# A change to a kernel

A Trainium2 kernel in raw Bass. Each change is traced through the code before it is run; then its result is given, and at the end why.

## The inputs

From the reference program:

~~~python
kernel_name = 'mk_seq_preln_d1_jaxref_r8_1aa4ef'
_drawn_inputs = setup_inputs
def setup_inputs(seed: int=0):
    np.random.seed(seed)
    _w = jnp.asarray
    def _L0_attn_setup():
        import jax, jax.numpy as jnp
        import numpy as np
        B, S, D = (2, 256, 256)
        N_HEADS, N_KV_HEADS = (16, 4)
        HEAD_DIM = D // N_HEADS
        def _apply_rope(xh, positions):
            Dh = xh.shape[-1]
            half = Dh // 2
            freqs = 1.0 / 10000.0 ** (jnp.arange(half, dtype=jnp.float32) / half)
            angles = positions[:, None].astype(jnp.float32) * freqs[None, :]
            cos, sin = (jnp.cos(angles), jnp.sin(angles))
            xp = xh.reshape(*xh.shape[:-1], half, 2)
            x0, x1 = (xp[..., 0], xp[..., 1])
            r0 = x0 * cos - x1 * sin
            r1 = x0 * sin + x1 * cos
            return jnp.stack([r0, r1], axis=-1).reshape(xh.shape)
        key = jax.random.key(seed)
        ks = jax.random.split(key, 5)
        x = jax.random.normal(ks[0], (B, S, D), dtype=jnp.float32)
        W_q = jax.random.normal(ks[1], (D, D), dtype=jnp.float32) * 0.02
        W_k = jax.random.normal(ks[2], (D, N_KV_HEADS * HEAD_DIM), dtype=jnp.float32) * 0.02
        W_v = jax.random.normal(ks[3], (D, N_KV_HEADS * HEAD_DIM), dtype=jnp.float32) * 0.02
        W_o = jax.random.normal(ks[4], (D, D), dtype=jnp.float32) * 0.02
        return {'x': x, 'W_q': W_q, 'W_k': W_k, 'W_v': W_v, 'W_o': W_o}
    _L0_attn_in = _L0_attn_setup()
    def _L0_ffn_setup():
        import jax, jax.numpy as jnp
        import numpy as np
        D_MODEL = 256
        HIDDEN = int(2 * D_MODEL * 4 / 3)
        def ternary_quant(w):
            s = jnp.mean(jnp.abs(w))
            q = jnp.clip(jnp.round(w / s), -1.0, 1.0) * s
            return w + jax.lax.stop_gradient(q - w)
        key = jax.random.key(seed)
        k0, k1, k2, k3 = jax.random.split(key, 4)
        x = jax.random.normal(k0, (4, 512, D_MODEL), dtype=jnp.float32)
        std_in = 1.0 / np.sqrt(D_MODEL)
        std_h = 1.0 / np.sqrt(HIDDEN)
        w1 = jax.random.uniform(k1, (HIDDEN, D_MODEL), jnp.float32, -std_in, std_in)
        w3 = jax.random.uniform(k2, (HIDDEN, D_MODEL), jnp.float32, -std_in, std_in)
        w2 = jax.random.uniform(k3, (D_MODEL, HIDDEN), jnp.float32, -std_h, std_h)
        return {'x': x, 'w1': w1, 'w3': w3, 'w2': w2}
    _L0_ffn_in = _L0_ffn_setup()
    _d = {'L0_attn_x': _L0_attn_in['x'], 'L0_attn_W_q': _L0_attn_in['W_q'], 'L0_attn_W_k': _L0_attn_in['W_k'], 'L0_attn_W_v': _L0_attn_in['W_v'], 'L0_attn_W_o': _L0_attn_in['W_o'], 'L0_ffn_w1': _L0_ffn_in['w1'], 'L0_ffn_w3': _L0_ffn_in['w3'], 'L0_ffn_w2': _L0_ffn_in['w2']}
    _x0 = _d['L0_attn_x']
    _d['L0_attn_x'] = jax.random.normal(jax.random.fold_in(jax.random.key(seed), 1), (4, 256, 256), dtype=_x0.dtype)
    del _x0
    return _d
def setup_inputs(seed=0):
    import zlib
    import numpy as np
    out = dict(_drawn_inputs(seed))
    spreads = {}
    factors = {'L0_attn_W_q': 8.0,
     'L0_attn_W_k': 8.0,
     'L0_attn_W_v': 8.0,
     'L0_attn_W_o': 8.0,
     'L0_ffn_w1': 6.838,
     'L0_ffn_w3': 6.662,
     'L0_ffn_w2': 6.673}
    for name, (base, spread) in spreads.items():
        noise = np.random.default_rng([zlib.crc32(name.encode()), seed]).standard_normal(out[name].shape)
        drawn = base * np.exp(spread * noise) if base else spread * noise
        out[name] = jnp.asarray(drawn.astype(out[name].dtype))
    for name, factor in factors.items():
        out[name] = (out[name] * factor).astype(out[name].dtype)
    return out
~~~

## The kernel

This version passes the check below. Parts that the changes do not touch are left out, as marked.

~~~python
from contextlib import ExitStack
import numpy as np
import concourse.bass as bass
from concourse import mybir
F32 = mybir.dt.float32
BF16 = mybir.dt.bfloat16
F16 = mybir.dt.float16
ALU = mybir.AluOpType
ACT = mybir.ActivationFunctionType
AX = mybir.AxisListType
P = 128
NB, S, D = 4, 256, 256
NT = NB * S // P
HD, NKV, REP = 16, 4, 4
NH = NKV * REP
NQK = NH + NKV
QKV = D + 2 * NKV * HD
KC = D // P
HID = int(2 * D * 4 / 3)
CH = 6
HC = 114
HP = CH * HC
LAST = HID - (CH - 1) * HC
# ... lines 24 to 31 stand in the diff
    ctx = ExitStack()
    with ctx:
        def sb(name, shape, dt=F32):
            return ctx.enter_context(nc.sbuf_tensor(name, shape, dt))
        def sem(name):
            return ctx.enter_context(nc.semaphore(name))
        x_sb = sb("x_sb", [P, NT, D])
        x1 = sb("x1", [P, NT, D])
        wqkv_sb = sb("wqkv_sb", [P, KC, QKV])
        wo_sb = sb("wo_sb", [P, KC, D])
        cst = sb("cst", [P, P + 4 * HD])
        id32 = cst[:, 0:P]
        cos = cst[:, P:P + 2 * HD].rearrange("p (q d) -> p q d", q=2)
        sin = cst[:, P + 2 * HD:P + 4 * HD].rearrange("p (q d) -> p q d", q=2)
        idb = sb("idb", [P, P], BF16)
        idh = sb("idh", [P, P], F16)
        ones = sb("ones", [P, P])
# ... lines 49 to 52 left out
        hn = sb("hn", [P, NT, D])
# ... lines 54 to 70 left out
        oT = sb("oT", [P, 2, KC, P])
        st2 = sb("st2", [P, NT, 6])
        mv2 = sb("mv2", [P, NT, 2])
        rs2 = sb("rs2", [P, NT, 2])
        h2 = sb("h2", [P, 2, D])
        h2T = sb("h2T", [P, 2, KC, NB * S], F16)
        w1n = sb("w1n", [HC, CH, D])
        w3n = sb("w3n", [HC, CH, D])
# ... lines 79 to 84 stand in the diff
        thr = sb("thr", [P, 3])
        nthr = sb("nthr", [P, 3])
        sgate = sb("sgate", [P, 1])
        sout = sb("sout", [P, 2])
# ... lines 89 to 99 stand in the diff
        in_x = [sem(f"in_x{b}") for b in range(NB)]
# ... lines 101 to 107 stand in the diff
        p0k_ready, p1k_ready = sem("p0k_ready"), sem("p1k_ready")
        p0_ready, r1_ready, p1_ready, parts_ready = sem("p0_ready"), sem("r1_ready"), sem("p1_ready"), sem("parts_ready")
        stack_psum, stack_act, stack_dve = sem("stack_psum"), sem("stack_act"), sem("stack_dve")
        max_psum, max_done, nms_ready = sem("max_psum"), sem("max_done"), sem("nms_ready")
        nmT_psum, nmT_ready, mrows = sem("nmT_psum"), sem("nmT_ready"), sem("mrows")
        score_psum, exp_done, pv_done = sem("score_psum"), sem("exp_done"), sem("pv_done")
        ot_ready, o_psum, on_ready = sem("ot_ready"), sem("o_psum"), sem("on_ready")
        oT_psum, oT_ready, wo_psum, x1_ready = sem("oT_psum"), sem("oT_ready"), sem("wo_psum"), sem("x1_ready")
# ... lines 116 to 124 stand in the diff
            def load_x(b):
                sp.dma_start(x_sb[:, 2 * b:2 * b + 2, :],
                             x[b].rearrange("(t p) d -> p t d", p=P)).then_inc(in_x[b], 16)
            load_x(0)
            sp.dma_start(cst[:, :], consts).then_inc(in_cst, 16)
            for i, w in enumerate(wqkv):
                n0 = (0, D, D + NKV * HD)[i]
                sp.dma_start(wqkv_sb[:, :, n0:n0 + w.shape[1]],
# ... lines 133 to 137 left out
            for i, (w, wn) in enumerate(((w1, w1n), (w3, w3n))):
                sp.dma_start(wn[:, 0:CH - 1, :],
                             w[0:(CH - 1) * HC, :].rearrange("(c p) d -> p c d", p=HC)).then_inc(in_w[i], 16)
                sp.dma_start(wn[0:LAST, CH - 1, :], w[(CH - 1) * HC:HID, :]).then_inc(in_w[i], 16)
            sp.dma_start(w2n[:, :, 0:HID], w2.rearrange("(k p) h -> p k h", p=P)).then_inc(in_w[2], 16)
            def max_rows(b):
                sp.wait_ge(nmT_ready, b + 1)
                for m in range(MROW):
                    sp.dma_start(qs[SLOT + m:SLOT + m + 1, b % 2, :, :],
# ... lines 147 to 157 stand in the diff
                                              (vst[:, :, :, HD:HD + 1], 1.0),
                                              (ks[SLOT:SLOT + MROW, :, :, :], 1.0), (ones[:, :], 1.0))):
                nc.gpsimd.memset(dst, value).then_inc(pool_init, 1)
                pool.wait_ge(pool_init, n + 1)
            steps = [0]
            def chain(ins):
                steps[0] += 1
                ins.then_inc(pool_step, 1)
                pool.wait_ge(pool_step, steps[0])
# ... lines 167 to 173 left out
            def rsqrt2(b):
                pool.wait_ge(var2, b + 1)
                rsqrt(rs2, mv2, b).then_inc(rstd2, 1)
            def split(t):
# ... lines 178 to 187 left out
                nc.gpsimd.tensor_tensor(heads(r1), heads(rq), part[:, i, :, 1, :], ALU.subtract).then_inc(r1_ready, 1)
# ... lines 189 to 192 left out
                nc.gpsimd.tensor_tensor(k[:, :, 2, :], heads(r1)[:, NH:NQK], k[:, :, 4, :], ALU.subtract
                                        ).then_inc(parts_ready, 1)
# ... lines 195 to 200 stand in the diff
            split(1)
            rsqrt1(2)
# ... lines 203 to 205 left out
            for b in range(NB):
                if b >= 1:
                    rsqrt2(b - 1)
# ... lines 209 to 215 stand in the diff
            nc.scalar.activation(idb[:, :], id32, ACT.Copy).then_inc(idents, 1)
            nc.scalar.activation(idh[:, :], id32, ACT.Copy).then_inc(idents, 1)
            def evac_hT(t):
                act.wait_ge(hT_psum, t + 1)
                nc.scalar.activation(hT[:, t % 2].rearrange("p k n -> p (k n)"), bank(2 + t % 2, D), ACT.Copy).then_inc(hT_ready, 1)
# ... lines 221 to 233 left out
            def split1(t):
                act.wait_ge(r1_ready, t + 1)
                src = r1[:, t % 4, 0:NH * HD].rearrange("p (h d) -> p h d", d=HD).unsqueeze(2)
                nc.scalar.activation(part[:, t % 4, 0:NH, 3:5, :], src.broadcast_to([P, NH, 2, HD]),
                                     ACT.Copy).then_inc(p1_ready, 1)
            def evac_q(b, i):
                act.wait_ge(stack_psum, 5 * b + i + 1)
                half, qt = i % 2, i // 2
                nc.scalar.activation(qs[0:SLOT, b % 2, 8 * half:8 * half + 8, qt * P:(qt + 1) * P],
                                     ps[0:SLOT, i, :].bitcast(BF16).rearrange("p (h n) -> p h n", n=P),
# ... lines 244 to 250 stand in the diff
                    act.wait_ge(o_psum, 2 * b)
                nc.scalar.activation(ot[:, 2 * half:2 * half + 2, :].rearrange("p k s -> p (k s)"),
                                     bank(6), ACT.Copy).then_inc(ot_ready, 1)
            def exps(b, v):
# ... lines 255 to 258 left out
                src = ps[:, 2 * (n % 2):2 * (n % 2) + 2, :].rearrange("p a s -> p (a s)")
                nc.scalar.activation(pt[:, n % 3].rearrange("p r s -> p (r s)"), src, ACT.Exp,
                                     scale=float(HD) ** -0.5).then_inc(exp_done, 1)
            def split_h2(b, qt):
# ... lines 263 to 283 stand in the diff
                evac_v(t)
                split0(t)
# ... lines 286 to 297 left out
            for b in range(NB):
                t = 2 * b + 4
                if t < NT:
                    evac_hT(t)
                    evac_hT(t + 1)
# ... lines 303 to 310 stand in the diff
                        if v == 1:
                            evac_v(t + 1)
# ... lines 313 to 316 left out
                            split0(t + 1)
                        if v == 5:
# ... lines 319 to 371 stand in the diff
                ins.then_inc(dve_step, 1)
                dve.wait_ge(dve_step, steps[0])
            def stats(src, st, mv, b, signal):
                for qt in range(2):
                    ins = nc.vector.bn_stats(st[:, 2 * b + qt, :], src[:, 2 * b + qt, :])
                    ins.then_inc(dve_step, 1)
                    steps[0] += 1
                dve.wait_ge(dve_step, steps[0])
                for qt in range(2):
                    last = nc.vector.bn_aggr(mv[:, 2 * b + qt, :], st[:, 2 * b + qt, :])
# ... lines 382 to 436 left out
            def normalise(b, qt):
# ... lines 438 to 440 left out
                o = bank(qt).rearrange("p (k r c) -> p k r c", k=NKV, r=REP)
                rd = rden[:, qt].rearrange("p (k r) -> p k r", k=NKV)
                chain(nc.vector.reciprocal(rd, o[:, :, :, HD]))
                nc.vector.tensor_tensor(on[:, qt].rearrange("p r k d -> p k r d"), o[:, :, :, 0:HD],
                                        rd.unsqueeze(3).broadcast_to([P, NKV, REP, HD]),
                                        ALU.mult).then_inc(on_ready, 1)
# ... lines 447 to 453 stand in the diff
                    t = 2 * b + qt
                    if b >= 1:
                        dve.wait_ge(h2T_psum, t - 1)
                    nc.vector.tensor_scalar(h2[:, qt, :], x1[:, t, :], mv2[:, t, 0:1], rs2[:, t, 1:2],
                                            ALU.subtract, ALU.mult).then_inc(h2_ready, 1)
            def split_h2(b, qt):
# ... lines 460 to 470 stand in the diff
                norm1(b)
            rope(0)
            rope(1)
            for b in range(2, NB):
                dve.wait_ge(in_x[b], 16)
                stats(x_sb, st1, mv1, b, var1)
# ... lines 477 to 491 left out
            for b in range(NB):
# ... lines 493 to 495 left out
                    normalise(b - 1, 1)
# ... lines 497 to 502 stand in the diff
                    layer_norm2_stats(b - 1)
                for v in range(8):
                    if b + 1 < NB:
                        row_max(b + 1, 2 * v)
# ... lines 507 to 515 stand in the diff
                if b + 2 < NB:
                    evac_q(b + 2, 1)
                    evac_q(b + 2, 3)
# ... lines 519 to 578 stand in the diff
                pe.wait_ge(normed1, t + 1)
# ... lines 580 to 583 left out
                for k in range(KC):
                    last = nc.tensor.transpose(bank(2 + t % 2)[:, k * P:(k + 1) * P], hn[:, t, k * P:(k + 1) * P], id32)
                last.then_inc(hT_psum, 1)
# ... lines 587 to 609 left out
            def stack_k(b):
# ... lines 611 to 616 left out
                last.then_inc(stack_psum, 1)
            def max_scores(b, w):
                qt, kv, rp = w // 8, (w // 2) % 4, w % 2
                n = 16 * b + w
                if w == 0:
                    pe.wait_ge(stack_act, 2 * b + 2)
                    pe.wait_ge(stack_dve, 3 * b + 3)
                if w == 0 and b >= 1:
# ... lines 625 to 630 stand in the diff
                    last = nc.tensor.matmul(bank(4 + w % 2)[:, r * S:(r + 1) * S],
                                            qs[0:SLOT, b % 2, (2 * rp + r) * NKV + kv, qt * P:(qt + 1) * P],
                                            ks[0:SLOT, b % 2, kv, :], start=True, stop=True)
                last.then_inc(max_psum, 1)
            def scores(b, v):
                n, kv, kt = 8 * b + v, v // 2, v % 2
                if v == 0:
                    pe.wait_ge(mrows, 16 * MROW * (b + 1))
                    pe.wait_ge(pool_init, 4)
                if v == 0:
                    pe.wait_ge(stack_act, 2 * min(b + 2, NB))
                    pe.wait_ge(stack_dve, 3 * min(b + 2, NB) - 1)
# ... lines 643 to 648 stand in the diff
                    last = nc.tensor.matmul(bank(2 * (n % 2) + h), ks[0:SLOT + MROW, b % 2, kv, kt * P:(kt + 1) * P],
                                            qs[0:SLOT + MROW, b % 2, 2 * h * NKV + kv:(2 * h + 1) * NKV + kv + 1:NKV, :],
                                            start=True, stop=True)
                last.then_inc(score_psum, 1)
            def pv(b, v):
                n, kv, kt = 8 * b + v, v // 2, v % 2
                pe.wait_ge(exp_done, n + 1)
                if v == 0:
# ... lines 657 to 662 stand in the diff
                    last = nc.tensor.matmul(ps[VW * r:VW * (r + 1), 6, (kv % 2) * S:(kv % 2 + 1) * S],
                                            vst[:, 2 * b + kt, kv, :], pt[:, n % 3, r, :],
                                            start=(kt == 0), stop=(kt == 1))
                last.then_inc(pv_done, 1)
            def tr_max(b):
                pe.wait_ge(nms_ready, b + 1)
                dst = ps[0:MROW * NH, 5, 0:S // 2].bitcast(BF16)
                for qt in range(2):
                    last = nc.tensor.transpose(dst[:, qt * P:(qt + 1) * P], nms[:, qt].rearrange("p m h -> p (m h)"), idb[:, :])
                last.then_inc(nmT_psum, 1)
            def tr_o(b, qt):
                if qt == 0:
                    pe.wait_ge(ot_ready, 2 * b + 2)
                    pe.wait_ge(stack_act, 2 * min(b + 3, NB))
                    pe.wait_ge(stack_dve, 3 * min(b + 3, NB) - 1)
                for kv in range(NKV):
                    last = nc.tensor.transpose(bank(qt)[:, kv * P:(kv + 1) * P], ot[:, kv, qt * P:(qt + 1) * P], id32)
                last.then_inc(o_psum, 1)
            def tr_on(b, qt):
                pe.wait_ge(on_ready, 2 * b + qt + 1)
                if b + 1 < NB:
                    pe.wait_ge(max_done, 16 * (b + 2))
# ... lines 685 to 705 stand in the diff
            project(1)
# ... lines 707 to 725 left out
            for b in range(NB):
# ... lines 727 to 730 left out
                if t < NT:
                    pe.wait_ge(stack_act, 2 * (b + 2))
                    pe.wait_ge(stack_dve, 3 * (b + 2) - 1)
# ... lines 734 to 738 left out
                if t < NT:
                    if b >= 1:
# ... lines 741 to 746 stand in the diff
                for v in range(8):
                    scores(b, v)
# ... lines 749 to 765 stand in the diff
                    for i in range(4):
                        stack_q(b + 2, i)
                    if b >= 1:
                        pe.wait_ge(h2lo, 2 * b)
                    else:
                        pe.wait_ge(v_ready, 6)
# ... lines 772 to 844 stand in the diff
    freq = (np.float32(1.0) / np.float32(10000.0) ** (np.arange(half, dtype=np.float32) / np.float32(half))).astype(np.float32)
    ang = np.arange(S, dtype=np.float32)[:, None] * freq[None, :]
    c, s = np.cos(ang).astype(np.float32), np.sin(ang).astype(np.float32)
    cos = np.repeat(c, 2, axis=1)
    sin = np.stack([-s, s], axis=-1).reshape(S, HD)
# ... lines 850 to 864 left out
~~~

## The check

Each version is built for the chip and then run in the instruction-level simulator with its race detector on. The run must end, and the outputs must be finite and agree with the reference within bounds. A version can fail by a data race, a semaphore race, a deadlock, NaN or inf, wrong values, a read of memory that it has not written, or a refusal by the build. The simulator fills memory that was never written with NaN and refuses most reads of bytes that still belong to an earlier tile.

## Change 1, to the kernel above

~~~diff
--- before.py
+++ after.py
@@ -24,8 +24,8 @@
 SLOT = 6 * HD
 MROW = 3
 EPS = 1e-5
-GT = 512
-NG = NB * S // GT
+UPS = (1, 2, 1, 2, 1, 2, 1, 2)
+NU = NB * CH
 W3SHIFT = 2.0 ** -6
 VW = 32
 def build(nc, x, wqkv, wo, w1, w3, w2, consts, out):
@@ -79,6 +79,7 @@
         w2n = sb("w2n", [P, KC, HP])
         tern = sb("tern", [P, 3, CH * D], F16)
         tpos = sb("tpos", [P, CH * D], F16)
+        tneg = sb("tneg", [P, CH * D], F16)
         wabs = sb("wabs", [P, CH * D], BF16)
         wsum = sb("wsum", [P, 3])
         scl = sb("scl", [P, 3])
@@ -89,11 +90,11 @@
         w1T = sb("w1T", [P, KC, HP], F16)
         w3T = sb("w3T", [P, KC, HP], F16)
         w2T = sb("w2T", [HC, CH, D], F16)
-        u = sb("u", [HC, 2, GT])
-        uv = sb("uv", [HC, 2, GT])
-        g = sb("g", [HC, 2, GT])
-        gT = sb("gT", [HC, 2, CH, GT], F16)
-        y = sb("y", [P, 2, D])
+        u = sb("u", [HC, 3, S])
+        uv = sb("uv", [HC, 3, S])
+        g = sb("g", [HC, 3, S])
+        gT = sb("gT", [HC, 2, NU, S], F16)
+        y = hn
         ps = ctx.enter_context(nc.psum_tensor("ps", [P, 8, 512], F32))
         def bank(i, n=512):
             return ps[:, i, 0:n]
@@ -101,7 +102,7 @@
         in_cst, in_wqkv, in_wo = sem("in_cst"), sem("in_wqkv"), sem("in_wo")
         in_w = [sem(f"in_w{i}") for i in range(3)]
         pool_init, dve_pad, idents = sem("pool_init"), sem("dve_pad"), sem("idents")
-        dve_step, pool_step, act_step = sem("dve_step"), sem("pool_step"), sem("act_step")
+        dve_step, pool_step = sem("dve_step"), sem("pool_step")
         var1, rstd1, normed1 = sem("var1"), sem("rstd1"), sem("normed1")
         hT_psum, hT_ready, qkv_psum = sem("hT_psum"), sem("hT_ready"), sem("qkv_psum")
         rope_prod, v_ready, roped = sem("rope_prod"), sem("v_ready"), sem("roped")
@@ -116,9 +117,19 @@
         var2, rstd2, h2_ready, h2T_psum = sem("var2"), sem("rstd2"), sem("h2_ready"), sem("h2T_psum")
         h2hi, h2lo = sem("h2hi"), sem("h2lo")
         wsum_ready, wtot_psum, scale_ready, tern_ready = sem("wsum_ready"), sem("wtot_psum"), sem("scale_ready"), sem("tern_ready")
-        wT_psum, wT_ready = sem("wT_psum"), sem("wT_ready")
+        wT_psum, wT_act, wT_dve = sem("wT_psum"), sem("wT_act"), sem("wT_dve")
         up_psum, tanh_done, g_ready, ghi, glo = sem("up_psum"), sem("tanh_done"), sem("g_ready"), sem("ghi"), sem("glo")
-        down_psum, y_ready, stored = sem("down_psum"), sem("y_ready"), [sem(f"stored{i}") for i in range(2)]
+        down_psum, y_ready, stored = sem("down_psum"), sem("y_ready"), sem("stored")
+        def proj_bank(b, qt):
+            return bank((6, 3)[qt] if b == NB - 1 else 4 + qt, D)
+        def up_bank(n):
+            return 4 + n % 2 if n < NU - CH else (4, 5, 1)[n % 3]
+        def down_bank(t):
+            return bank((7, 2, 7)[t // 2])[:, (t % 2) * D:(t % 2 + 1) * D] if t < NT - 2 else bank((2, 3)[t % 2], D)
+        def h2_bank(b, qt):
+            return bank(qt if b == NB - 1 else 7, D).rearrange("p (k n) -> p k n", k=KC)
+        def first_unit(v):
+            return sum(UPS[:v])
         block = ctx.enter_context(nc.Block())
         @block.sync
         def _(sp):
@@ -147,11 +158,13 @@
                                  nmT[m * NH:(m + 1) * NH, b % 2, :]).then_inc(mrows, 16)
             for b in range(NB):
                 max_rows(b)
-            for t in range(NT):
-                sp.wait_ge(y_ready, t + 1)
-                sp.dma_start(out[t // 2, (t % 2) * P:(t % 2 + 1) * P, :], y[:, t % 2, :]).then_inc(stored[t % 2], 16)
-            for i in range(2):
-                sp.wait_ge(stored[i], 16 * (NT // 2))
+            for b in range(NB - 1):
+                sp.wait_ge(y_ready, b + 1)
+                sp.dma_start(out[b].rearrange("(t p) d -> p t d", p=P), y[:, 2 * b:2 * b + 2, :]).then_inc(stored, 16)
+            for qt in range(2):
+                sp.wait_ge(y_ready, NB + qt)
+                sp.dma_start(out[NB - 1, qt * P:(qt + 1) * P, :], y[:, NT - 2 + qt, :]).then_inc(stored, 16)
+            sp.wait_ge(stored, 16 * (NB + 1))
         @block.gpsimd
         def _(pool):
             for n, (dst, value) in enumerate(((mhalf[:, :], -0.5), (vst[:, :, :, :], 0.0),
@@ -195,6 +208,20 @@
                 pool.wait_ge(p1_ready, t + 1)
                 nc.gpsimd.tensor_tensor(q[:, :, 5, :], heads(r1)[:, 0:NH], q[:, :, 4, :], ALU.subtract
                                         ).then_inc(parts_ready, 1)
+            def ternary(i):
+                if i == 0:
+                    pool.wait_ge(scale_ready, 3)
+                n, m = (HC, CH * D) if i < 2 else (P, KC * HP)
+                src = (w1n, w3n, w2n)[i][:, :, :].rearrange("p c d -> p (c d)")
+                chain(nc.gpsimd.tensor_scalar(tpos[0:n, 0:m], src, thr[0:n, i:i + 1], None, ALU.is_gt))
+                chain(nc.gpsimd.tensor_scalar(tneg[0:n, 0:m], src, nthr[0:n, i:i + 1], None, ALU.is_lt))
+                nc.gpsimd.tensor_tensor(tern[0:n, i, 0:m], tneg[0:n, 0:m], tpos[0:n, 0:m],
+                                        ALU.subtract).then_inc(tern_ready, 1)
+                pool.wait_ge(tern_ready, i + 1)
+            def gate_lo(n):
+                pool.wait_ge(ghi, n + 1)
+                nc.gpsimd.tensor_tensor(gT[:, 1, n, :], g[:, n % 3, :], gT[:, 0, n, :],
+                                        ALU.subtract).then_inc(glo, 1)
             rsqrt1(0)
             rsqrt1(1)
             split(0)
@@ -209,7 +236,12 @@
                 if b + 2 < NB:
                     split(2 * b + 4)
                     split(2 * b + 5)
-            rsqrt2(NB - 1)
+                if b < 3:
+                    ternary(b)
+            for n in range(NU):
+                if n == 2 * CH + 3:
+                    rsqrt2(NB - 1)
+                gate_lo(n)
         @block.scalar
         def _(act):
             act.wait_ge(in_cst, 16)
@@ -244,7 +276,7 @@
                                      ACT.Copy).then_inc(stack_act, 1)
             def evac_oT(b, qt):
                 act.wait_ge(oT_psum, 2 * b + qt + 1)
-                nc.scalar.activation(oT[:, qt].rearrange("p k n -> p (k n)"), bank(4 + qt, D), ACT.Copy).then_inc(oT_ready, 1)
+                nc.scalar.activation(oT[:, qt].rearrange("p k n -> p (k n)"), proj_bank(b, qt), ACT.Copy).then_inc(oT_ready, 1)
             def evac_ot(b, half):
                 act.wait_ge(pv_done, 8 * b + 4 * half + 4)
                 if b >= 1 and half == 0:
@@ -263,21 +295,35 @@
                 t = 2 * b + qt
                 act.wait_ge(h2T_psum, t + 1)
                 nc.scalar.activation(h2T[:, 0, :, t * P:(t + 1) * P],
-                                     bank(7, D).rearrange("p (k n) -> p k n", k=KC), ACT.Copy).then_inc(h2hi, 1)
+                                     h2_bank(b, qt), ACT.Copy).then_inc(h2hi, 1)
             def weight_sums():
                 for i, wn in enumerate((w1n, w3n, w2n)):
                     n = HC if i < 2 else P
                     act.wait_ge(in_w[i], 32 if i < 2 else 16)
                     if i == 0:
-                        act.wait_ge(dve_pad, 5)
+                        act.wait_ge(dve_pad, 4)
                     else:
-                        act.wait_ge(act_step, i)
+                        act.wait_ge(wsum_ready, i)
                     src = wn[:, :, :].rearrange("p c d -> p (c d)")
                     m = src.shape[1]
                     nc.scalar.activation(wabs[0:n, 0:m], src, ACT.Abs,
-                                         accum_out=wsum[0:n, i:i + 1]).then_inc(act_step, 1)
-                act.wait_ge(act_step, 3)
-                nc.scalar.activation(idh[:, :], idb[:, :], ACT.Copy).then_inc(wsum_ready, 1)
+                                         accum_out=wsum[0:n, i:i + 1]).then_inc(wsum_ready, 1)
+            def evac_wT(w):
+                for k in range(KC):
+                    act.wait_ge(wT_psum, 2 * w + k + 1)
+                    nc.scalar.activation((w1T, w3T)[w][:, k, :], bank(6 + k).bitcast(F16)[:, 0:HP], ACT.Copy,
+                                         scale=1.0 if w == 0 else W3SHIFT).then_inc(wT_act, 1)
+            def tanh(n):
+                act.wait_ge(up_psum, n + 1)
+                if n == 0:
+                    act.wait_ge(scale_ready, 4)
+                if n >= 3:
+                    act.wait_ge(g_ready, n - 2)
+                nc.scalar.activation(u[:, n % 3, :], ps[0:HC, up_bank(n), 0:S], ACT.Tanh,
+                                     scale=sgate[0:HC, :]).then_inc(tanh_done, 1)
+            def gate_hi(n):
+                act.wait_ge(g_ready, n + 1)
+                nc.scalar.activation(gT[:, 0, n, :], g[:, n % 3, :], ACT.Copy).then_inc(ghi, 1)
             evac_hT(0)
             evac_hT(1)
             for t in range(2):
@@ -303,8 +349,15 @@
                 if b >= 1:
                     evac_oT(b - 1, 0)
                     evac_oT(b - 1, 1)
+                if b >= 2:
+                    evac_wT(b - 2)
                 for v in range(8):
                     exps(b, v)
+                    if b == NB - 1:
+                        for n in range(first_unit(v), first_unit(v + 1)):
+                            if n >= 1:
+                                gate_hi(n - 1)
+                            tanh(n)
                     if t < NT:
                         if v == 0:
                             evac_v(t)
@@ -319,53 +372,36 @@
                             split1(t + 1)
                     if v == 4:
                         evac_ot(b, 0)
-                    if b >= 1 and v == 5:
+                    if b >= 1 and v == (3 if b == NB - 1 else 5):
                         split_h2(b - 1, 0)
-                    if b >= 1 and v == 7:
+                    if b >= 1 and v == (5 if b == NB - 1 else 7):
                         split_h2(b - 1, 1)
                 evac_ot(b, 1)
                 if b + 2 < NB:
                     evac_q(b + 2, 0)
                     evac_q(b + 2, 2)
-            evac_oT(NB - 1, 0)
-            evac_oT(NB - 1, 1)
-            for i in range(6):
-                act.wait_ge(wT_psum, i + 1)
-                k = i % 2
-                if i < 4:
-                    dst = (w1T, w3T)[i // 2][:, k, :]
-                    src = bank(4 + k).bitcast(F16)[:, 0:HP]
-                    nc.scalar.activation(dst, src, ACT.Copy, scale=1.0 if i < 2 else W3SHIFT).then_inc(wT_ready, 1)
-                else:
-                    dst = w2T[:, :, k * P:(k + 1) * P]
-                    src = ps[0:HC, 4 + k, :].bitcast(F16)[:, 0:CH * P].rearrange("p (c n) -> p c n", c=CH)
-                    nc.scalar.activation(dst, src, ACT.Copy).then_inc(wT_ready, 1)
-            split_h2(NB - 1, 0)
-            split_h2(NB - 1, 1)
-            for gi in range(NG):
-                for c in range(CH + 1):
-                    n = gi * CH + c
-                    if c < CH:
-                        act.wait_ge(up_psum, n + 1)
-                        if n == 0:
-                            act.wait_ge(scale_ready, 2)
-                        if n >= 2:
-                            act.wait_ge(g_ready, n - 1)
-                        nc.scalar.activation(u[:, n % 2, :], ps[0:HC, 2 * (n % 2), :], ACT.Tanh,
-                                             scale=sgate[0:HC, :]).then_inc(tanh_done, 1)
-                    if c >= 1:
-                        m = n - 1
-                        act.wait_ge(g_ready, m + 1)
-                        if gi >= 1:
-                            act.wait_ge(down_psum, 4 * gi)
-                        nc.scalar.activation(gT[:, 0, c - 1, :], g[:, m % 2, :], ACT.Copy).then_inc(ghi, 1)
+            b, n = NB - 1, 2 * CH
+            gate_hi(n - 1)
+            tanh(n)
+            evac_oT(b, 0)
+            evac_oT(b, 1)
+            gate_hi(n)
+            for i in range(1, 4):
+                tanh(n + i)
+                gate_hi(n + i)
+            split_h2(b, 0)
+            split_h2(b, 1)
+            tanh(n + 4)
+            for n in range(2 * CH + 5, NU):
+                tanh(n)
+                gate_hi(n - 1)
+            gate_hi(NU - 1)
         @block.vector
         def _(dve):
             nc.vector.memset(w1n[96:HC, CH - 1, :], 0.0).then_inc(dve_pad, 1)
             nc.vector.memset(w3n[96:HC, CH - 1, :], 0.0).then_inc(dve_pad, 1)
             nc.vector.memset(w2n[:, :, HID:HP], 0.0).then_inc(dve_pad, 1)
             nc.vector.memset(wsum[:, :], 0.0).then_inc(dve_pad, 1)
-            nc.vector.memset(scl[:, :], 0.0).then_inc(dve_pad, 1)
             steps = [0]
             def chain(ins):
                 steps[0] += 1
@@ -447,7 +483,7 @@
             def residual(b, qt):
                 t = 2 * b + qt
                 dve.wait_ge(wo_psum, t + 1)
-                nc.vector.tensor_tensor(x1[:, t, :], x_sb[:, t, :], bank(4 + qt, D), ALU.add).then_inc(x1_ready, 1)
+                nc.vector.tensor_tensor(x1[:, t, :], x_sb[:, t, :], proj_bank(b, qt), ALU.add).then_inc(x1_ready, 1)
             def norm2(b):
                 dve.wait_ge(rstd2, b + 1)
                 for qt in range(2):
@@ -460,11 +496,42 @@
                 t = 2 * b + qt
                 dve.wait_ge(h2hi, t + 1)
                 sl = slice(t * P, (t + 1) * P)
-                nc.vector.tensor_tensor(h2T[:, 1, :, sl], bank(7, D).rearrange("p (k n) -> p k n", k=KC),
+                nc.vector.tensor_tensor(h2T[:, 1, :, sl], h2_bank(b, qt),
                                         h2T[:, 0, :, sl], ALU.subtract).then_inc(h2lo, 1)
             def layer_norm2_stats(b):
                 dve.wait_ge(x1_ready, 2 * b + 2)
                 stats(x1, st2, mv2, b, var2)
+            def scales():
+                dve.wait_ge(wtot_psum, 1)
+                nc.vector.tensor_scalar(scl[:, :], bank(4, 3), 1.0 / (HID * D), None, ALU.mult).then_inc(scale_ready, 1)
+                dve.wait_ge(scale_ready, 1)
+                nc.vector.tensor_scalar(thr[:, :], scl[:, :], 0.5, None, ALU.mult).then_inc(scale_ready, 1)
+                nc.vector.tensor_scalar(nthr[:, :], scl[:, :], -0.5, None, ALU.mult).then_inc(scale_ready, 1)
+                nc.vector.tensor_scalar(sgate[:, :], scl[:, 0:1], -0.5, None, ALU.mult).then_inc(scale_ready, 1)
+                chain(nc.vector.tensor_tensor(sout[:, 0:1], scl[:, 0:1], scl[:, 1:2], ALU.mult))
+                chain(nc.vector.scalar_tensor_tensor(sout[:, 1:2], sout[:, 0:1], -0.5 / W3SHIFT, scl[:, 2:3],
+                                                     ALU.mult, ALU.mult))
+            def evac_w2T():
+                for k in range(KC):
+                    dve.wait_ge(wT_psum, 4 + k + 1)
+                    nc.vector.tensor_copy(w2T[:, :, k * P:(k + 1) * P],
+                                          ps[0:HC, 2 + k, :].bitcast(F16)[:, 0:CH * P].rearrange("p (c n) -> p c n", c=CH)
+                                          ).then_inc(wT_dve, 1)
+            def gate(n):
+                yb = ps[0:HC, up_bank(n), :]
+                dve.wait_ge(tanh_done, n + 1)
+                if n >= 3:
+                    dve.wait_ge(glo, n - 2)
+                chain(nc.vector.scalar_tensor_tensor(uv[:, n % 3, :], u[:, n % 3, :], 1.0, yb[:, 0:S],
+                                                     ALU.add, ALU.mult))
+                nc.vector.tensor_tensor(g[:, n % 3, :], uv[:, n % 3, :], yb[:, S:2 * S], ALU.mult).then_inc(g_ready, 1)
+            def output(n):
+                dve.wait_ge(down_psum, n + 1)
+                t = 2 * n if n < NB - 1 else NB - 1 + n
+                e = t + 2 if n < NB - 1 else t + 1
+                src = ps[:, (7, 2, 7, 2, 3)[n], 0:(e - t) * D].rearrange("p (t d) -> p t d", d=D)
+                nc.vector.scalar_tensor_tensor(y[:, t:e, :], src, sout[:, 1:2], x1[:, t:e, :],
+                                               ALU.mult, ALU.add).then_inc(y_ready, 1)
             for b in range(2):
                 dve.wait_ge(in_x[b], 16)
                 stats(x_sb, st1, mv1, b, var1)
@@ -497,6 +564,10 @@
                 if t < NT:
                     rope(t)
                     rope(t + 1)
+                if b == 0:
+                    scales()
+                if b == NB - 1:
+                    evac_w2T()
                 if b >= 1:
                     residual(b - 1, 0)
                     residual(b - 1, 1)
@@ -507,9 +578,12 @@
                         row_max(b + 1, 2 * v + 1)
                     if b >= 1 and v == 0:
                         norm2(b - 1)
-                    if b >= 1 and v == 6:
+                    if b == NB - 1:
+                        for n in range(first_unit(v), first_unit(v + 1)):
+                            gate(n)
+                    if b >= 1 and v == (3 if b == NB - 1 else 6):
                         split_h2(b - 1, 0)
-                    if b >= 1 and v == 7:
+                    if b >= 1 and v == (5 if b == NB - 1 else 7):
                         split_h2(b - 1, 1)
                 if b + 1 < NB:
                     split_max(b + 1)
@@ -519,60 +593,27 @@
                     evac_k(b + 2)
                 if b + 1 < NB:
                     evac_max(b + 1)
-                if b == NB - 1:
-                    dve.wait_ge(wtot_psum, 1)
-                    chain(nc.vector.tensor_scalar(scl[:, :], bank(4, 3), 1.0 / (HID * D), None, ALU.mult))
-                    nc.vector.tensor_scalar(thr[:, :], scl[:, :], 0.5, None, ALU.mult)
-                    nc.vector.tensor_scalar(nthr[:, :], scl[:, :], -0.5, None, ALU.mult)
-                    nc.vector.tensor_scalar(sgate[:, :], scl[:, 0:1], -0.5, None, ALU.mult).then_inc(scale_ready, 1)
-                    chain(nc.vector.tensor_tensor(sout[:, 0:1], scl[:, 0:1], scl[:, 1:2], ALU.mult))
-                    nc.vector.scalar_tensor_tensor(sout[:, 1:2], sout[:, 0:1], -0.5 / W3SHIFT, scl[:, 2:3],
-                                                   ALU.mult, ALU.mult).then_inc(scale_ready, 1)
-                    for i, wn in enumerate((w1n, w3n, w2n)):
-                        n = HC if i < 2 else P
-                        src = wn[:, :, :].rearrange("p c d -> p (c d)")
-                        m = src.shape[1]
-                        chain(nc.vector.tensor_scalar(tpos[0:n, 0:m], src, thr[0:n, i:i + 1], None, ALU.is_gt))
-                        nc.vector.scalar_tensor_tensor(tern[0:n, i, 0:m], src, nthr[0:n, i:i + 1], tpos[0:n, 0:m],
-                                                       ALU.is_lt, ALU.subtract).then_inc(tern_ready, 1)
-                        dve.wait_ge(tern_ready, i + 1)
-            b = NB - 1
+            b, n = NB - 1, 2 * CH
             normalise(b, 0)
             normalise(b, 1)
+            output(0)
+            gate(n)
+            gate(n + 1)
             residual(b, 0)
             residual(b, 1)
             layer_norm2_stats(b)
+            gate(n + 2)
             norm2(b)
+            gate(n + 3)
+            output(1)
             split_h2(b, 0)
             split_h2(b, 1)
-            def gate(n):
-                yb = 2 * (n % 2)
-                dve.wait_ge(tanh_done, n + 1)
-                if n >= 2:
-                    dve.wait_ge(glo, n - 1)
-                chain(nc.vector.scalar_tensor_tensor(uv[:, n % 2, :], u[:, n % 2, :], 1.0, ps[0:HC, yb, :],
-                                                     ALU.add, ALU.mult))
-                nc.vector.tensor_tensor(g[:, n % 2, :], uv[:, n % 2, :], ps[0:HC, yb + 1, :],
-                                        ALU.mult).then_inc(g_ready, 1)
-            def gate_lo(n):
-                gi, c = n // CH, n % CH
-                dve.wait_ge(ghi, n + 1)
-                nc.vector.tensor_tensor(gT[:, 1, c, :], g[:, n % 2, :], gT[:, 0, c, :],
-                                        ALU.subtract).then_inc(glo, 1)
-            for gi in range(NG):
-                for c in range(CH + 1):
-                    n = gi * CH + c
-                    if c < CH:
-                        gate(n)
-                    if c >= 1:
-                        gate_lo(n - 1)
-                for j in range(GT // P):
-                    t = gi * (GT // P) + j
-                    dve.wait_ge(down_psum, t + 1)
-                    if t >= 2:
-                        dve.wait_ge(stored[t % 2], 16 * (t // 2))
-                    nc.vector.scalar_tensor_tensor(y[:, t % 2, :], bank(6 + t % 2, D), sout[:, 1:2], x1[:, t, :],
-                                                   ALU.mult, ALU.add).then_inc(y_ready, 1)
+            for n in range(2 * CH + 4, NU):
+                gate(n)
+                if n == NU - 3:
+                    output(2)
+            output(3)
+            output(4)
         @block.tensor
         def _(pe):
             def tr_h(t):
@@ -625,6 +666,8 @@
                     pe.wait_ge(nmT_ready, b)
                 if w == 0 and b >= 2:
                     pe.wait_ge(x1_ready, 2 * (b - 1))
+                if n == 16:
+                    pe.wait_ge(scale_ready, 1)
                 if n >= 2:
                     pe.wait_ge(max_done, n - 1)
                 for r in range(2):
@@ -643,6 +686,8 @@
                     pe.wait_ge(hT_ready, min(2 * b + 6, NT))
                     if b >= 1:
                         pe.wait_ge(on_ready, 2 * b)
+                if b == NB - 1 and v == 1:
+                    pe.wait_ge(wT_dve, 2)
                 if n >= 2:
                     pe.wait_ge(exp_done, n - 1)
                 for h in range(2):
@@ -657,6 +702,8 @@
                     pe.wait_ge(v_ready, min(2 * b + 5, NT))
                     if b >= 1:
                         pe.wait_ge(ot_ready, 2 * b)
+                    if b >= 2:
+                        pe.wait_ge(wT_act, 2 * (b - 1))
                 if v == 4:
                     pe.wait_ge(ot_ready, 2 * b + 1)
                 for r in range(REP):
@@ -685,21 +732,68 @@
                     pe.wait_ge(nmT_ready, b + 2)
                 o = on[:, qt].rearrange("p r k d -> p (r k d)")
                 for k in range(KC):
-                    last = nc.tensor.transpose(bank(4 + qt)[:, k * P:(k + 1) * P], o[:, k * P:(k + 1) * P], id32)
+                    last = nc.tensor.transpose(proj_bank(b, qt)[:, k * P:(k + 1) * P], o[:, k * P:(k + 1) * P], id32)
                 last.then_inc(oT_psum, 1)
             def out_proj(b, qt):
                 pe.wait_ge(oT_ready, 2 * b + qt + 1)
                 if b == 0 and qt == 0:
                     pe.wait_ge(in_wo, 16)
                 for k in range(KC):
-                    last = nc.tensor.matmul(bank(4 + qt, D), oT[:, qt, k, :], wo_sb[:, k, :],
+                    last = nc.tensor.matmul(proj_bank(b, qt), oT[:, qt, k, :], wo_sb[:, k, :],
                                             start=(k == 0), stop=(k == KC - 1))
                 last.then_inc(wo_psum, 1)
             def tr_h2(b, qt):
                 pe.wait_ge(h2_ready, 2 * b + qt + 1)
                 for k in range(KC):
-                    last = nc.tensor.transpose(bank(7)[:, k * P:(k + 1) * P], h2[:, qt, k * P:(k + 1) * P], id32)
+                    last = nc.tensor.transpose(h2_bank(b, qt)[:, k, :], h2[:, qt, k * P:(k + 1) * P], id32)
                 last.then_inc(h2T_psum, 1)
+            def tr_w(w, k, bk):
+                pe.wait_ge(tern_ready, w + 1)
+                for c in range(CH):
+                    if w < 2:
+                        last = nc.tensor.transpose(bank(bk).bitcast(F16)[:, c * HC:(c + 1) * HC],
+                                                   tern[0:HC, w, c * D + k * P:c * D + (k + 1) * P], idh[0:HC, 0:HC])
+                    else:
+                        last = nc.tensor.transpose(ps[0:HC, bk, :].bitcast(F16)[:, c * P:(c + 1) * P],
+                                                   tern[:, 2, k * HP + c * HC:k * HP + (c + 1) * HC], idh[:, :])
+                last.then_inc(wT_psum, 1)
+            def up(n):
+                f, c = n // CH, n % CH
+                if c == 0:
+                    pe.wait_ge(h2lo, 2 * f + 2)
+                if n == 0:
+                    pe.wait_ge(wT_act, 4)
+                    pe.wait_ge(x1_ready, 2 * NB - 2)
+                if 2 <= n < NU - CH + 2:
+                    pe.wait_ge(g_ready, n - 1)
+                if n == NU - CH + 2:
+                    pe.wait_ge(h2lo, 2 * NB)
+                if n >= NU - CH + 3:
+                    pe.wait_ge(g_ready, n - 2)
+                for m, wT in enumerate((w1T, w3T)):
+                    for i in range(2 * KC):
+                        k, part_ = i // 2, i % 2
+                        last = nc.tensor.matmul(ps[0:HC, up_bank(n), m * S:(m + 1) * S], wT[:, k, c * HC:(c + 1) * HC],
+                                                h2T[:, part_, k, f * S:(f + 1) * S],
+                                                start=(i == 0), stop=(i == 2 * KC - 1))
+                last.then_inc(up_psum, 1)
+            def down_chunk(t, c):
+                f, j = t // 2, t % 2
+                for h in range(2):
+                    last = nc.tensor.matmul(down_bank(t), gT[:, h, f * CH + c, j * P:(j + 1) * P], w2T[:, c, :],
+                                            start=(c == 0 and h == 0), stop=(c == CH - 1 and h == 1))
+                return last
+            def down(t):
+                pe.wait_ge(glo, CH * (t // 2 + 1))
+                if t == 0:
+                    pe.wait_ge(wT_dve, 2)
+                    pe.wait_ge(h2lo, 2 * NB - 2)
+                if t == 4:
+                    pe.wait_ge(y_ready, 1)
+                for c in range(CH):
+                    last = down_chunk(t, c)
+                if t % 2:
+                    last.then_inc(down_psum, 1)
             tr_h(0)
             tr_h(1)
             project(0)
@@ -741,6 +835,22 @@
                         pe.wait_ge(ot_ready, 2 * b)
                     project(t)
                     project(t + 1)
+                if b == 0:
+                    pe.wait_ge(wsum_ready, 3)
+                    pe.wait_ge(pool_init, 5)
+                    pe.wait_ge(max_done, 16)
+                    nc.tensor.matmul(bank(4, 3), ones[:, :], wsum[:, :], start=True, stop=True).then_inc(wtot_psum, 1)
+                if b == 2:
+                    pe.wait_ge(idents, 2)
+                if b >= 2:
+                    pe.wait_ge(ot_ready, 2 * b)
+                    tr_w(b - 2, 0, 6)
+                    pe.wait_ge(stack_dve, 3 * NB)
+                    pe.wait_ge(h2lo, 2 * b - 2)
+                    tr_w(b - 2, 1, 7)
+                if b == NB - 1:
+                    tr_w(2, 0, 2)
+                    tr_w(2, 1, 3)
                 if b >= 1:
                     out_proj(b - 1, 0)
                     out_proj(b - 1, 1)
@@ -749,17 +859,23 @@
                     if b + 1 < NB:
                         max_scores(b + 1, 2 * v)
                         max_scores(b + 1, 2 * v + 1)
+                    if b == NB - 1:
+                        for n in range(first_unit(v), first_unit(v + 1)):
+                            up(n)
                     if v >= 1:
                         pv(b, v - 1)
-                    if b >= 1 and v == 3:
+                    if b >= 1 and v == (2 if b == NB - 1 else 3):
                         pe.wait_ge(v_ready, min(2 * b + 6, NT))
                         pe.wait_ge(stack_dve, 3 * min(b + 2, NB))
                         if b >= 2:
                             pe.wait_ge(h2lo, 2 * b - 2)
+                            pe.wait_ge(wT_act, 2 * (b - 1))
                         tr_h2(b - 1, 0)
-                    if b >= 1 and v == 6:
+                    if b >= 1 and v == (4 if b == NB - 1 else 6):
                         pe.wait_ge(h2lo, 2 * b - 1)
                         tr_h2(b - 1, 1)
+                    if b == NB - 1 and v >= 6:
+                        down(v - 6)
                 pv(b, 7)
                 if b + 2 < NB:
                     pe.wait_ge(exp_done, 8 * b + 8)
@@ -772,73 +888,38 @@
                     stack_k(b + 2)
                 if b + 1 < NB:
                     tr_max(b + 1)
-                if b == NB - 1:
-                    pe.wait_ge(wsum_ready, 1)
-                    pe.wait_ge(pool_init, 5)
-                    pe.wait_ge(x1_ready, 2 * b)
-                    nc.tensor.matmul(bank(4, 3), ones[:, :], wsum[:, :], start=True, stop=True).then_inc(wtot_psum, 1)
-            b = NB - 1
+            b, n = NB - 1, 2 * CH
             tr_o(b, 0)
             tr_o(b, 1)
+            up(n)
             tr_on(b, 0)
             tr_on(b, 1)
+            up(n + 1)
             out_proj(b, 0)
             out_proj(b, 1)
+            up(n + 2)
+            down(2)
+            up(n + 3)
+            down(3)
+            tr_h2(b, 0)
+            tr_h2(b, 1)
+            up(n + 4)
+            up(n + 5)
+            up(n + 6)
+            up(n + 7)
+            down(4)
+            up(n + 8)
+            down(5)
+            pe.wait_ge(y_ready, 2)
             pe.wait_ge(x1_ready, 2 * NB)
-            pe.wait_ge(idents, 2)
-            for i in range(6):
-                k, w = i % 2, i // 2
-                pe.wait_ge(tern_ready, w + 1)
-                if i >= 2:
-                    pe.wait_ge(wT_ready, i - 1)
-                for c in range(CH):
-                    if w < 2:
-                        src = tern[0:HC, w, c * D + k * P:c * D + (k + 1) * P]
-                        last = nc.tensor.transpose(bank(4 + k).bitcast(F16)[:, c * HC:(c + 1) * HC], src, idh[0:HC, 0:HC])
-                    else:
-                        src = tern[:, 2, k * HP + c * HC:k * HP + (c + 1) * HC]
-                        last = nc.tensor.transpose(ps[0:HC, 4 + k, :].bitcast(F16)[:, c * P:(c + 1) * P], src, idh[:, :])
-                last.then_inc(wT_psum, 1)
-            pe.wait_ge(h2lo, 2 * NB - 2)
-            tr_h2(b, 0)
-            pe.wait_ge(h2lo, 2 * NB - 1)
-            tr_h2(b, 1)
-            def up(n):
-                gi, c = n // CH, n % CH
-                yb = 2 * (n % 2)
-                if c == 0:
-                    pe.wait_ge(h2lo, (gi + 1) * (GT // P))
-                if n == 0:
-                    pe.wait_ge(wT_ready, 4)
-                    pe.wait_ge(on_ready, 2 * NB)
-                if n >= 2:
-                    pe.wait_ge(g_ready, n - 1)
-                for m, wT in enumerate((w1T, w3T)):
-                    for i in range(2 * KC):
-                        k, part_ = i // 2, i % 2
-                        last = nc.tensor.matmul(ps[0:HC, yb + m, :], wT[:, k, c * HC:(c + 1) * HC],
-                                                h2T[:, part_, k, gi * GT:(gi + 1) * GT],
-                                                start=(i == 0), stop=(i == 2 * KC - 1))
-                last.then_inc(up_psum, 1)
-            def down(gi, j):
-                t = gi * (GT // P) + j
-                if j == 0:
-                    pe.wait_ge(glo, CH * (gi + 1))
-                if t == 0:
-                    pe.wait_ge(wT_ready, 6)
-                    pe.wait_ge(h2lo, 2 * NB)
-                if t >= 2:
-                    pe.wait_ge(y_ready, t - 1)
-                for c in range(CH):
-                    for h in range(2):
-                        last = nc.tensor.matmul(bank(6 + t % 2, D), gT[:, h, c, j * P:(j + 1) * P], w2T[:, c, :],
-                                                start=(c == 0 and h == 0), stop=(c == CH - 1 and h == 1))
-                last.then_inc(down_psum, 1)
-            for gi in range(NG):
-                for c in range(CH):
-                    up(gi * CH + c)
-                for j in range(GT // P):
-                    down(gi, j)
+            for c in range(CH):
+                if c < 3:
+                    up(n + 9 + c)
+                pe.wait_ge(glo, 3 * CH + c + 1)
+                for t in (6, 7):
+                    last = down_chunk(t, c)
+                    if c == CH - 1:
+                        last.then_inc(down_psum, 1)
 _W = ("L0_attn_W_q", "L0_attn_W_k", "L0_attn_W_v", "L0_attn_W_o", "L0_ffn_w1", "L0_ffn_w3", "L0_ffn_w2")
 def _constants():
     half = HD // 2
~~~

### Trace

1. Hunks in order.
- Constants: `UPS`, `NU=24` replace `GT`, `NG`.
- SBUF: `tneg` added (3072 B). `u/uv/g` go from 4096 to 3072 B each. `gT` goes from 12288 to 24576 B. `y` (2048 B) becomes an alias of `hn`.
- Semaphores: `act_step` gone, `wT_ready` split into `wT_act`/`wT_dve`, single `stored`; helpers `proj_bank`, `up_bank`, `down_bank`, `h2_bank`, `first_unit`.
- SP: five stores. Pool: `ternary`, `gate_lo`. ACT: `idh` second write removed, `evac_wT`, `tanh`, `gate_hi`, new order.
- DVE: `scl` memset removed, `scales`, `evac_w2T`, `gate`, `output`.
- PE: `tr_w`, `up`, `down`, early `wtot` in bank 4, up work inside b=3.

2. Space: growth is 12288+3072-3072-2048 = 10240 B. Lines 49-70 are partly hidden, so no total can be formed; the visible buffers leave room below 208 KiB.

3. Scales. Is everything written before use? `wsum` memset is the fourth pad and ACT waits `dve_pad, 4`. `scl` is fully written from `bank(4, 3)`, so its memset was not needed. PE waits `wsum_ready, 3`, `pool_init, 5` (five Pool memsets) and `max_done, 16`, so batch 0's bank 4 reads are over. The call of `weight_sums` sits in left-out lines; the printed ACT loop does not contain it, which suggests lines 286-297, ahead of the loop. A hidden wait on `dve_pad` cannot be judged.

4. Could `max_scores(1,0)` overwrite bank 4 early? `if n == 16: pe.wait_ge(scale_ready, 1)` closes it. `scale_ready` rises 1..4 on DVE, a strict FIFO; Pool waits 3 for `thr`/`nthr`, ACT waits 4 for `sgate`. `sout` is chained.

5. Pool `ternary(i)`: `tpos` and `tneg` are chained, `tern` is `tneg - tpos`, the same value as before; the wait on `tern_ready, i + 1` protects reuse. Weight loads are ordered through ACT's `in_w` waits, `wsum_ready` and `wtot_psum`. The operands are SBUF only, legal for this engine. Widths: 1536, and 2*684 = 1368.

6. `tr_w`, banks 6/7. b=2: `ot_ready, 4` frees bank 6; `stack_dve, 12` and `h2lo, 2` free bank 7. b=3: `ot_ready, 6`, `h2lo, 4`. Readers: ACT waits `wT_psum` 1,2 then 3,4. The next writers are `pv` v=0 with `wT_act` 2 or 4, and `tr_h2` with the same. For w=2, banks 2/3 were last read by `exps` n=23, and `pv(2,7)` waited `exp_done, 24`. `scores(3,1)` (n=25, banks 2,3) waits `wT_dve, 2`. Rows in F16: 1368 and 1536 B, below 2048.
Does this order hang? DVE `evac_w2T` precedes `residual(2)`, while PE issues `tr_w(2)` before `out_proj(2)`; `tr_w(2)` needs `tern_ready, 3`, Pool's b=2 work, which needs `var2, 2` from DVE in b=2. No cycle.

7. In-loop units: `first_unit` = 0,1,3,4,6,7,9,10,12. up(0) waits `h2lo, 2`, `wT_act, 4`, `x1_ready, 6`, which frees banks 4/5. v=1: up(2) reuses bank 4 and waits `g_ready, 1`. v=3: gate(5) waits `glo, 3`; its `gate_hi(2)` ran in ACT v=2. v=7: up(11) waits `g_ready, 10`, gate(9) from v=6. ACT puts `exps(v)` first and PE puts `scores(v)` before `up`, so neither blocks the other. `tr_h2(2,0)` at v=2 is copied at v=3, `tr_h2(2,1)` at v=4 waits `h2lo, 5`, copied at v=5. down(0) at v=6 waits `glo, 6` and `h2lo, 6`, so bank 7 is free.

8. Three-slot buffers. `g[n%3]` is rewritten after `glo, n - 2`, meaning gate_lo(n-3) is done and therefore gate_hi(n-3). `u[n%3]` waits `g_ready, n - 2`; `uv` follows from that through `tanh_done`. `gT` has 24 slots, so no reuse. Pool's read of `g` is ordered by `ghi`, which ACT raises after waiting `g_ready`.

9. Tail progress. PE: tr_o, up12, tr_on, up13, out_proj, up14, down2, up15, down3, tr_h2. DVE: output0, gate12, gate13, residual, stats, gate14, norm2, gate15, output1, split. Suspicious spot: norm2 needs `rstd2, 4`, and Pool runs it at n=15 after gate_lo(14). That needs gate_hi(14), hence gate(14), which DVE issues before norm2. ACT reaches gate_hi(14) before tanh(15). It completes. output(1) needs `down_psum, 2` from down(3), issued after up15, whose `g_ready, 14` is met. ACT's `split_h2` follows gate_hi(15); gate(15) precedes DVE's output(1), and tr_h2 does not wait on either.

10. Last third. Up banks: 18→4, 19→5, 20→1, 21→4, 22→5, 23→1. up(18) waits 17 and up(19) waits 18, covering n-2. up(20) waits `h2lo, 8`, so bank 1's h2 is read. up(21) waits 19, up(22) waits 20, up(23) waits 21: exactly n-3 finished. down(4) needs `glo, 18`; gate_hi(17) follows tanh(18), and up(18) is already issued. Final chunks: c=0 needs glo 19 (gate_hi(18) after tanh(19)), c=1 needs 20 after tanh(20), c=2 needs 21 after tanh(21); each up is issued. DVE output(2) after gate(21) needs down(5), issued before up(21).

11. PSUM in the tail. Bank 6 for `proj_bank(3,0)`: tr_o waited `ot_ready, 8`. Bank 3: exp 32 was awaited by pv(3,7). h2 banks 0/1: tr_on waited `on_ready, 8`. Bank 7 for down(4): `y_ready, 1`. Bank 2 for t=6: `y_ready, 2`; bank 3 for t=7: `x1_ready, 8`. The Trainium skill's PSUM page says `first_mm` clears bits, not data, over the whole bank on the 32-partition quadrants the matmul writes. Do two open groups of `up` or `down` ever share one? down(0)/(1), the up halves, down(2)/(3) and down(4)/(5) are each finished before the next start, and interleaved t=6,7 use separate banks 2 and 3.

12. Output. `down_psum` rises at t=1,3,5,6,7, matching output(0..4), with tiles 0-1, 2-3, 4-5, 6, 7 and banks 7,2,7,2,3. `y = hn`: PE's `tr_h` reads precede, in PE order, the matmuls behind `down_psum`. SP waits y_ready 1,2,3,4,5 and `stored, 80`, five DMAs of 16; no partial wait exists.

13. Forecast: no fault appears. The riskiest new accesses are the bank 1 reuse by up(20), closed by `pe.wait_ge(h2lo, 2 * NB)`, and the bank 4 scale read, closed by the n == 16 wait. The residual risk is in hidden lines and space. A pass is expected.

Verdict before the run: it passes the check (chance of passing: 86 in 100).

### Result

The version passed the check.

## Why change 1 passed

A near version deadlocked:

~~~text
DeadlockException: Deadlock detected!
simulate(): machine quiescent with 51 timeline(s) still parked — deadlock:
  core 0 I-1060: parked on SemWait { wait: SyncWait { sync_type: semaphore, id: 153, ant_name: Some("h2hi"), wait_mode: sem_ge_imm, wait_value: Some(5), wait_reg: None }, receive_overhead_ns: 7 }
  core 0 I-2150: parked on SemWait { wait: SyncWait { sync_type: semaphore, id: 164, ant_name: Some("g_ready"), wait_mode: sem_ge_imm, wait_value: Some(5), wait_reg: None }, receive_overhead_ns: 29 }
[cut]
~~~

From that version to this one:

~~~diff
--- before.py
+++ after.py
@@ -579,11 +579,11 @@
                     if b >= 1 and v == 0:
                         norm2(b - 1)
+                    if b == NB - 1:
+                        for n in range(first_unit(v), first_unit(v + 1)):
+                            gate(n)
                     if b >= 1 and v == (3 if b == NB - 1 else 6):
                         split_h2(b - 1, 0)
                     if b >= 1 and v == (5 if b == NB - 1 else 7):
                         split_h2(b - 1, 1)
-                    if b == NB - 1:
-                        for n in range(first_unit(v), first_unit(v + 1)):
-                            gate(n)
                 if b + 1 < NB:
                     split_max(b + 1)
~~~

The place that could most easily break is `v == 3` with `b == NB - 1`, where `first_unit(3)` is 4 and `first_unit(4)` is 6. ACT runs `gate_hi(3)`, `tanh(4)`, `gate_hi(4)`, `tanh(5)` and only then `split_h2(2, 0)`, which raises `h2hi` to 5. `gate_hi(4)` waits for `g_ready` 5, which DVE's `gate(4)` supplies. In the passing version the `gate(n)` loop stands before `split_h2(b - 1, 0)` on DVE, so `gate(4)` does not sit behind the wait for `h2hi` 5.

The near version has the loop after both splits. DVE then waits at `dve.wait_ge(h2hi, t + 1)` with t = 4, before `gate(4)`, while ACT waits for `g_ready` 5 before its own split. Each stands behind the other on an in-order queue. The message shows `h2hi` at `wait_value: Some(5)` (I-1060) and `g_ready` at `Some(5)` (I-2150). It names no engines. In the printed code only DVE's `split_h2` waits for `h2hi`, so the first is `split_h2(2, 0)`. `g_ready` 5 is awaited by ACT's `gate_hi(4)` and also by PE's `up(6)` at `v == 4`; as the code writes ACT's block before DVE's and PE's after it, the higher number I-2150 is likely PE's `up(6)`, which waits for the same missing `gate(4)`, and ACT's wait would be among the cut lines.

The deciding rule comes from the code's waits together with the PSUM page's strict FIFO for ScalarE and VectorE. At `v == 5` the old order would close the same kind of cycle through `h2hi` 6 and `g_ready` 8 (not run).

On a chip. No chip run of this version is shown, and a pass in the simulator leaves that open.

The trace in hindsight. The forecast was right. Step 7 came nearest: it counted the units and placed the copies at `v == 3` and `v == 5`. It checked one DVE gate against ACT's `gate_hi(2)` and ACT's order against PE's, but did not compare the order of gates and splits on DVE and ACT, which is what the near version got wrong. Step 13 named banks 1 and 4 as the riskiest accesses and left this one unnamed. Step 2's claim that space remains rested on left-out buffers, and step 3's placement of `weight_sums` on left-out lines; the accepted build and the completed run settle both for the checker.

To carry over. When new units of work are interleaved into loops on two in-order engines that signal each other both ways, write out each engine's order within one trip and check that every wait's producer does not stand behind a wait that needs the other engine's later work.
